# A change to a kernel

A Trainium2 kernel in raw Bass. Each change is traced through the code before it is run; then its result is given, and at the end why.

## The inputs

From the reference program:

~~~python
kernel_name = 'mk_dlrm_tower_d1_rec_r8_8ad175'
~~~

The reference program's inputs, by name, type and shape:

~~~text
dense_ctx: float32 [1024, 16]
ids: int32 [1024, 39]
tbl_0: float32 [12500, 16]
tbl_1: float32 [125000, 16]
tbl_2: float32 [125000, 16]
tbl_3: float32 [1250, 16]
tbl_4: float32 [1250, 16]
tbl_5: float32 [1250, 16]
tbl_6: float32 [1250, 16]
tbl_7: float32 [1250, 16]
tbl_8: float32 [12500, 16]
tbl_9: float32 [125000, 16]
tbl_10: float32 [12500, 16]
tbl_11: float32 [12500, 16]
tbl_12: float32 [1250, 16]
tbl_13: float32 [1000, 16]
tbl_14: float32 [1250, 16]
tbl_15: float32 [12500, 16]
tbl_16: float32 [12500, 16]
tbl_17: float32 [125000, 16]
tbl_18: float32 [125000, 16]
tbl_19: float32 [125000, 16]
tbl_20: float32 [1000, 16]
tbl_21: float32 [1000, 16]
tbl_22: float32 [125000, 16]
tbl_23: float32 [1250, 16]
tbl_24: float32 [125000, 16]
tbl_25: float32 [1000, 16]
tbl_26: float32 [12500, 16]
tbl_27: float32 [125000, 16]
tbl_28: float32 [125000, 16]
tbl_29: float32 [125000, 16]
tbl_30: float32 [125000, 16]
tbl_31: float32 [1250, 16]
tbl_32: float32 [1250, 16]
tbl_33: float32 [1250, 16]
tbl_34: float32 [1000, 16]
tbl_35: float32 [1250, 16]
tbl_36: float32 [1250, 16]
tbl_37: float32 [125000, 16]
tbl_38: float32 [125000, 16]
W_top1: float32 [400, 512]
b_top1: float32 [512]
W_top2: float32 [512, 256]
b_top2: float32 [256]
W_top3: float32 [256, 1]
L0_rec_f0: float32 [1521, 128]
L0_rec_f1: float32 [4992, 128]
L0_rec_f2: float32 [4992, 128]
~~~

## The kernel

This version passes the check below. Parts that the changes do not touch are left out, as marked.

~~~python
from contextlib import ExitStack
import concourse.bass as bass
from concourse import mybir
F32 = mybir.dt.float32
F32R = mybir.dt.float32r
I32 = mybir.dt.int32
ALU = mybir.AluOpType
ACT = mybir.ActivationFunctionType
AX = mybir.AxisListType
P = 128
B, NF, D = 1024, 39, 16
M = 128
BT = B // P
QG = 4
GB = P // QG
GN = GB * D
JT = GN // P
TB = P // D
TPB = QG * JT
NG = QG * BT
NT = TPB * BT
FC = NF + 1
SHIFTS = NF // 2 + 1
BLK = P // NF
KT = SHIFTS // BLK
FAR = BLK * KT
K0 = KT + 1
SEL = BLK * NF
ROW_PARTS = [(0, NF), (NF, NF), (2 * NF, NF), (SEL, P - SEL)]
EXTRA = P - SEL
FAR_TILES, FAR_FIELD = 4, NF - FAR
ROWS = [P - k if k < FAR_TILES else SEL for k in range(KT)]
FIRST_ROWS = [SEL] * KT + [2 * NF]
SPLIT = (1, 3)
COPIES = [2 if k in SPLIT else 1 for k in range(KT)]
LEFT_FIELD, LEFT_PARTNER, LEFT_RUNS = EXTRA, EXTRA + FAR, 4
LEFT_N = FAR_FIELD - LEFT_FIELD
LEFT_PAIRS = LEFT_RUNS * LEFT_N
# ... lines 39 to 46 stand in the diff
BANKS = 6
FUSED = (1, 3, 6, 9)
SCALED = tuple(c for c in range(CH) if c not in FUSED)
# ... lines 50 to 52 left out
PLACE = {c: 4 * i + (3 if i >= NSC // 2 else 0) for i, c in enumerate(SCALED)}
PLACES = 4 * NSC + 3
FUSE = {1: 1, 3: 5, 6: 9, 9: 14}
R0, R1 = 13, 17
NST = 17
# ... lines 58 to 90 stand in the diff
    return {u: n for n, u in enumerate(uses)}
def sum_bank_uses():
    uses = [("sum", 0)]
    for g in range(NG):
        bt, q = divmod(g, QG)
        if q and bt:
            uses.append(("l2", bt - 1, q - 1))
# ... lines 98 to 106 left out
def bank_uses():
    uses = []
# ... lines 109 to 117 left out
    bt, q = divmod(g, QG)
    return bt - 2 if q == 0 and bt >= 2 else None
RING_USE, READ_BY = ring_uses()
BANK_USES = bank_uses()
BANK = {u: n % BANKS for n, u in enumerate(BANK_USES)}
BANK_PREVIOUS = {u: BANK_USES[n - BANKS] for n, u in enumerate(BANK_USES) if n >= BANKS}
S_USE = small_bank_uses()
C_USE = sum_bank_uses()
# ... lines 126 to 139 stand in the diff
        def sb(name, shape, dt=F32):
            return ctx.enter_context(nc.sbuf_tensor(name, shape, dt))
        def ps(name, cols=512):
            return ctx.enter_context(nc.psum_tensor(name, [P, cols], F32))
        def sem(name):
            return ctx.enter_context(nc.semaphore(name))
        f1_high = sb("f1_high", [P, NF, M], F32R)
# ... lines 147 to 149 left out
        f0_left = sb("f0_left", [LEFT, M], F32R)
        w1_sb = sb("w1_sb", [P, 3, 512])
        w1_dense = sb("w1_dense", [P, 512])
        w2_sb = sb("w2_sb", [P, 4, 256])
        w3_sb = sb("w3_sb", [P, 2])
        b1_sb = sb("b1_sb", [P, 4])
        b2_sb = sb("b2_sb", [P, 2])
        ident = sb("ident", [P, P])
# ... lines 158 to 164 stand in the diff
        base = sb("base", [P, 2, GN])
        base_left, left_pairs = sb("base_left", [LEFT, GN]), sb("left_pairs", [LEFT, GN])
        left_x = sb("left_x", [LEFT, GN], F32R)
        shifted = sb("shifted", [P, KT - 1, GN])
        pairs = sb("pairs", [P, RING, GN])
        cur0_high = sb("cur0_high", [P, 2, GN], F32R)
# ... lines 171 to 176 left out
        G = sb("G", [P, 2 * FC * P])
# ... lines 178 to 180 left out
        left_f0 = G[0:LEFT, FC * P + (K0 + 1) * M:FC * P + (K0 + 3) * M].rearrange("p (i m) -> p i m", m=M)
        z0 = sb("z0", [P, 3 * P])
        z_dense = sb("z_dense", [P, B])
        h1 = sb("h1", [P, 4, P])
        h2 = sb("h2", [P, 2, P])
        y = h1[0:1, 0, :]
        z2 = h2[:, 0, :]
        y_col = block[:, 0:BT - 1]
# ... lines 189 to 196 stand in the diff
        f1_in, f1_high_ready, f1_ready = [sem(f"f1_in{i}") for i in range(3)], sem("f1_high_ready"), sem("f1_ready")
# ... lines 198 to 208 stand in the diff
        first_pairs, pairs_ready = sem("first_pairs"), sem("pairs_ready")
        cur0_summed, cur0_high_ready, cur0_ready = sem("cur0_summed"), sem("cur0_high_ready"), sem("cur0_ready")
        c_read = sem("c_read")
        y_filled, scaled, acc_steps = sem("y_filled"), sem("scaled"), sem("acc_steps")
        s_filled, s_read, block_made = sem("s_filled"), sem("s_read"), sem("block_made")
        g_read, half_ready = sem("g_read"), sem("half_ready")
        l2_filled = sem("l2_filled")
        last_read = sem("last_read")
        m1_filled, m2_filled, m3_filled, y_ready = sem("m1_filled"), sem("m2_filled"), sem("m3_filled"), sem("y_ready")
        t1_filled, t1_read, t2_filled, t2_read, t3_filled = (
            sem("t1_filled"), sem("t1_read"), sem("t2_filled"), sem("t2_read"), sem("t3_filled"))
# ... lines 220 to 223 left out
        FAR_RUNS = []
# ... lines 225 to 230 left out
        F0_EXT, F0_LOADS = 3, 2 * (2 * BLK - 1) + 2 + 2 * len(FAR_RUNS)
# ... lines 232 to 256 left out
        def load_left_f0(eng):
            for j in range(3):
                for r in range(LEFT_RUNS):
                    row = j * LEFT_PAIRS + r * LEFT_N
                    u, v = LEFT_FIELD, LEFT_PARTNER + r
                    eng.dma_start(left_f0[row:row + LEFT_N, 0, :], f0_rows(u, v, LEFT_N)).then_inc(left_f0_in, 16)
                    eng.dma_start(left_f0[row:row + LEFT_N, 1, :], f0_rows(v, u, LEFT_N)).then_inc(left_f0_in, 16)
        def y_bank(use):
            return Y[:, 512 * BANK[use]:512 * (BANK[use] + 1)]
        def bank(t, c):
            return y_bank(("chunk", t, c))
        def g_bank(n, r):
            if r < 2:
                return (S, C)[r][:]
# ... lines 271 to 340 stand in the diff
                    sp.dma_start(left_pairs[rows_j, :], left_pairs[0:LEFT_PAIRS, :]).then_inc(left_copied, 16)
                if g == 3:
                    sp.dma_start(f2_sb[:], f2.rearrange("(f g) m -> g f m", g=M)).then_inc(f2_in, 16)
                    sp.dma_start(w1_sb[:], w1[0:3 * P, :].rearrange("(k p) n -> p k n", p=P)).then_inc(mlp_in, 16)
                    sp.wait_ge(dense_zero, 2)
                    sp.dma_start(w1_dense[0:D, :], w1[3 * P:3 * P + D, :]).then_inc(mlp_in, 16)
                    sp.dma_start(w2_sb[:], w2.rearrange("(k p) n -> p k n", p=P)).then_inc(mlp_in, 16)
# ... lines 348 to 358 left out
            sp.wait_ge(y_out, 32)
        @blk.gpsimd
        def _(pool):
            pool.memset(ident[:], 0.0).then_inc(consts_made, 1)
            pool.memset(block[:], 1.0).then_inc(consts_made, 1)
            pool.wait_ge(consts_made, 2)
            pool.affine_select(out=ident[:], in_=ident[:], compare_op=ALU.not_equal, fill=1.0, base=0,
                               pattern=[[-1, P]], channel_multiplier=1).then_inc(consts_made, 1)
            pool.affine_select(out=block[:], in_=block[:], compare_op=ALU.is_ge, fill=0.0, base=0,
                               pattern=[[-D, TB]], channel_multiplier=1).then_inc(block_ready, 1)
# ... lines 369 to 389 stand in the diff
                if g >= 2:
                    pool.wait_ge(s_filled, S_USE["G", g - 2] + 1)
                for i in range(RB):
                    ins = pool.tensor_scalar(x_block[:, q % 2, :, i * FC:(i + 1) * FC], x_col[:, q, :, :],
                                             half_block[:, i:i + 1], None, ALU.mult)
                ins.then_inc(block_made, 1)
            def pair(g, k):
                z = RING_USE[g, k]
# ... lines 398 to 428 stand in the diff
            for g in range(NG):
                bt, q = divmod(g, QG)
                for j in range(JT):
                    t = JT * g + j
# ... lines 433 to 440 stand in the diff
                                left_products(g + 1)
                            elif ks[i] == "low":
                                left_low(g + 1)
# ... lines 444 to 451 stand in the diff
                        spread(g + 1)
        @blk.scalar
        def _(act):
            lo = 0
            for i, hi in enumerate(f1_cuts):
                act.dma_start(f1_raw[:, lo * M:hi * M].rearrange("p (f m) -> p f m", m=M),
                              f1.rearrange("(f g) m -> g f m", g=M)[:, lo:hi, :]).then_inc(f1_in[i], 16)
                lo = hi
            act.dma_start(dense_sb, dense.rearrange("(t p) c -> p t c", p=P)).then_inc(dense_in, 16)
            lo = 0
            for i, hi in enumerate(f1_cuts):
                act.wait_ge(f1_in[i], 16)
                act.activation(f1_high[:, lo:hi, :].rearrange("p f m -> p (f m)"), f1_raw[:, lo * M:hi * M],
                               ACT.Copy).then_inc(f1_high_ready, 1)
                lo = hi
            for h in range(2):
                act.wait_ge(dense_filled, h + 1)
                if h == 0:
# ... lines 470 to 499 stand in the diff
                               S[:, 0:JT * 2 * NF].rearrange("p (j f) -> p j f", j=JT)[:, :, 0:NF],
                               ACT.Copy).then_inc(s_read, 1)
            def split_cur0(g):
# ... lines 503 to 510 stand in the diff
                tiles = g_tiles(n)
                b0, nj = TB * (tiles[0] % TPB), len(tiles)
                to = g_half(tiles[0] // TPB)[:, :, b0:b0 + TB * nj].rearrange("p f (j r i) -> p r j i f", r=RT, i=RB)
                return act.activation(to[:, r, :, :, :],
                                      g_bank(n, r)[:, 0:nj * RB * FC].rearrange("p (j i f) -> p j i f", i=RB, f=FC),
                                      ACT.Copy)
            def read_g_banks(n):
                act.wait_ge(s_filled, S_USE["G", n] + 1)
# ... lines 519 to 522 left out
            def scale_chunk(t, c):
# ... lines 524 to 527 left out
                for i, f in enumerate(CH_F[c]):
                    ins = act.activation(scaled_x[:, :, PLACE[c] + i], where[:, i * M:(i + 1) * M], ACT.Copy,
                                         scale=x_col[:, t // JT % QG, t % JT, f:f + 1])
                ins.then_inc(scaled, 1)
            def relu1(bt, where, done):
                act.wait_ge(m1_filled, bt + 1)
                for m in range(4):
                    ins = act.activation(h1[:, m, :], where[:, m * P:(m + 1) * P], ACT.Relu, bias=b1_sb[:, m:m + 1])
                ins.then_inc(done, 1)
            def relu2(bt, where, done):
                act.wait_ge(m2_filled, bt + 1)
                for m in range(2):
                    ins = act.activation(h2[:, m, :], where[:, m * P:(m + 1) * P], ACT.Relu, bias=b2_sb[:, m:m + 1])
                ins.then_inc(done, 1)
            def read_y(bt, where, done):
# ... lines 543 to 553 stand in the diff
                    t = JT * g + j
                    with_mlp = mlp is not None and j == 0
                    for c in range(CH):
                        if c in SCALED:
                            scale_chunk(t, c)
# ... lines 559 to 571 stand in the diff
                        if g == NG - 1 and CH * j + c == AT_LAST_G - 2:
# ... lines 573 to 578 stand in the diff
            act.wait_ge(s_filled, S_USE["G", NG] + 1)
            read_g(NG, 0).then_inc(s_read, 1)
            read_g(NG, 2).then_inc(g_read, 1)
            relu2(BT - 2, late, last_read)
            read_y(BT - 2, late, last_read)
# ... lines 584 to 594 left out
        def _(dve):
# ... lines 596 to 604 left out
            for r, k, end in ((P, 0, FAR_TILES), (SEL, FAR_TILES, KT), (2 * NF, KT, K0)):
                dve.tensor_tensor(f0_sum[0:r, k:end, :], f0_sum[0:r, k:end, :], f0_mirror[0:r, k:end, :],
                                  ALU.add).then_inc(f0_ready, 1)
            lo = 0
            for i, hi in enumerate(f1_cuts):
                dve.wait_ge(f1_high_ready, i + 1)
                dve.tensor_tensor(f1_low[:, lo:hi, :].rearrange("p f m -> p (f m)"), f1_raw[:, lo * M:hi * M],
                                  f1_high[:, lo:hi, :].rearrange("p f m -> p (f m)").bitcast(F32),
# ... lines 613 to 644 stand in the diff
                                  ALU.subtract).then_inc(cur0_ready, 1)
                dve.tensor_reduce(z0[:, GB * g % (3 * P):GB * g % (3 * P) + GB],
                                  C[:].rearrange("p (b d) -> p b d", d=D), AX.X, ALU.add).then_inc(c_read, 1)
            def layer2_read(bt, part):
                z = z2
                dve.wait_ge(l2_filled, L2_PARTS * bt + part + 1)
                if part == 0:
                    dve.tensor_copy(z, C[:, 0:P]).then_inc(c_read, 1)
                else:
                    dve.wait_ge(c_read, C_USE["l2", bt, part])
                    dve.tensor_tensor(z, C[:, 0:P], z, ALU.add).then_inc(c_read, 1)
            def fuse(t, c):
                q, j = t // JT % QG, t % JT
                dve.wait_ge(y_filled, CH * t + c + 1)
                for i, f in enumerate(CH_F[c]):
# ... lines 660 to 666 left out
                    else:
# ... lines 668 to 672 left out
                        dve.scalar_tensor_tensor(to, src, x, acc, ALU.mult, ALU.add).then_inc(acc_steps, 1)
            def tile(t, g, q, j):
                n0 = NST * t
                fuse(t, FUSED[0])
# ... lines 677 to 683 stand in the diff
                dve.tensor_reduce(scaled_x[:, :, FIRST_SUM], scaled_x[:, :, 0:HALF],
                                  AX.X, ALU.add).then_inc(acc_steps, 1)
                fuse(t, FUSED[3])
                dve.wait_ge(scaled, NSC * t + NSC)
                dve.wait_ge(acc_steps, n0 + R1 - 1)
                if t >= CUR1_RING:
# ... lines 690 to 708 stand in the diff
            for r in (1, 3):
                dve.tensor_copy(last_b[:, r, :, :], g_bank(NG, r)[:, 0:RB * FC].rearrange("p (i f) -> p i f", f=FC))\
                   .then_inc(c_read if r == 1 else g_read, 1)
            dve.wait_ge(l2_filled, L2_PARTS * (BT - 1) + 1)
            dve.tensor_copy(z2, C[:, 0:P]).then_inc(c_read, 1)
        @blk.tensor
        def _(pe):
            pe.wait_ge(consts_made, 3)
            pe.wait_ge(dense_in, 16)
            for t in range(BT):
                ins = pe.matmul(Y[0:D, (4 + t // 4) * 512 + (t % 4) * P:(4 + t // 4) * 512 + (t % 4 + 1) * P],
                                dense_sb[:, t, :], ident[:], start=True, stop=True)
                if t % 4 == 3:
                    ins.then_inc(dense_filled, 1)
            def s_free(use):
                if S_BEFORE[use]:
                    pe.wait_ge(s_read, S_BEFORE[use])
                if X_BEFORE[use]:
# ... lines 727 to 745 stand in the diff
                ins.then_inc(s_filled, 1)
# ... lines 747 to 763 stand in the diff
            def bank_free(use):
                previous = BANK_PREVIOUS.get(use)
                if previous and previous[0] == "G":
                    _, n, r = previous
                    pe.wait_ge(g_read, 2 * n + r - 1)
                elif previous:
                    _, t, c = previous
# ... lines 771 to 774 left out
            def g_products(n):
# ... lines 776 to 780 left out
                tiles = g_tiles(n)
                pe.wait_ge(acc_steps, NST * (tiles[-1] + 1))
                pe.wait_ge(block_made, tiles[0] // JT + 1)
                for i, t in enumerate(tiles):
                    for r in (1, 2, 3, 0):
                        b = slice(r * RB * D, (r + 1) * RB * D)
                        ins = pe.matmul(g_bank(n, r)[:, i * RB * FC:(i + 1) * RB * FC], cur1[b, t % CUR1_RING, :],
                                        x_block[b, t // JT % 2, t % JT, :], start=True, stop=True)
                ins.then_inc(s_filled, 1)
            def layer2(bt, fs, first, end):
                half = g_half(bt)
                for f in fs:
                    ins = pe.matmul(C[:, 0:P], f2_sb[:, f, :], half[:, f, :], start=f == first, stop=f == end - 1)
                if fs[-1] == end - 1:
                    ins.then_inc(l2_filled, 1)
            def mlp1(bt, ms, where):
                cols = slice(P * bt, P * (bt + 1))
                for m in ms:
# ... lines 799 to 802 left out
                    ins = pe.matmul(where[:, w], w1_sb[:, 2, w], z2, start=False, stop=True)
                if ms[-1] == 3:
                    ins.then_inc(m1_filled, 1)
            def mlp2(where):
                for m in range(2):
                    for k in range(4):
                        ins = pe.matmul(where[:, m * P:(m + 1) * P], w2_sb[:, k, m * P:(m + 1) * P], h1[:, k, :],
                                        start=k == 0, stop=k == 3)
                ins.then_inc(m2_filled, 1)
            def mlp3(where):
                for k in range(2):
                    ins = pe.matmul(where[:, 0:1], h2[:, k, :], w3_sb[:, k:k + 1], start=k == 0, stop=k == 1)
                ins.then_inc(m3_filled, 1)
            def chunk(t, c):
                bank_free(("chunk", t, c))
                g, j = divmod(t, JT)
                lo, hi = CH_F[c][0], CH_F[c][-1] + 1
# ... lines 820 to 827 left out
            pe.wait_ge(dense_read, 2)
            pe.wait_ge(warm, 1)
# ... lines 830 to 849 stand in the diff
                    t = JT * g + j
                    if s == 0:
                        pe.wait_ge(cur0_ready, g + 1)
                        if g == QG + 1:
# ... lines 854 to 856 left out
                    if q and bt and s < len(L2_SLICES):
                        if s == 0:
                            pe.wait_ge(s_read, S_BEFORE["G", QG * bt - 1] + 1)
# ... lines 860 to 862 left out
                    if mlp is not None and j == 0:
# ... lines 864 to 868 left out
                            pe.wait_ge(c_read, C_USE["mlp", mlp, 1])
                            mlp2(C[:])
# ... lines 871 to 887 stand in the diff
                return pe.matmul(tail_bank(m), w[:, m * P:(m + 1) * P], z, start=start, stop=stop)
            def tail_first(m):
                tail1(m, w1_dense, z_dense[:, cols], True, False)
                tail1(m, w1_sb[:, 0, :], z0[:, P * (bt % 3):P * (bt % 3 + 1)], False, False)
            pe.wait_ge(g_read, 2 * NG)
            pe.wait_ge(c_read, C_USE["l2", BT - 2, L2_PARTS - 1] + 1)
# ... lines 894 to 946 left out
~~~

## The check

Each version is built for the chip and then run in the instruction-level simulator with its race detector on. The run must end, and the outputs must be finite and agree with the reference within bounds. A version can fail by a data race, a semaphore race, a deadlock, NaN or inf, wrong values, a read of memory that it has not written, or a refusal by the build. The simulator fills memory that was never written with NaN and refuses most reads of bytes that still belong to an earlier tile.

## Change 1, to the kernel above

~~~diff
--- before.py
+++ after.py
@@ -39,8 +39,9 @@
 LEFT = 3 * LEFT_PAIRS
 LEFT_COPIES = 2 * LEFT_RUNS + 4
 RING = 3
+FIRST = 2
 def ring_uses():
-    uses = [(0, k) for k in range(K0)] + [(g, k) for g in range(1, NG) for k in range(KT)]
+    uses = [(g, k) for g in range(NG) for k in range(K0 if g < FIRST else KT)]
     return {u: n for n, u in enumerate(uses)}, [K0 * g + k for g, k in uses]
 CH = 10
 CH_F = [range(4 * c, min(4 * c + 4, NF)) for c in range(CH)]
@@ -58,33 +59,40 @@
 SLOTS = JT * CH
 AT_SUM = [13 + 3 * k for k in range(K0)]
 AT_MLP2 = 5
-AT_X = (5, 15, 19, 23)
 AT_LEFT_HIGH = 24
 RT = 4
 RB = TB // RT
 AT_G, AT_LAST_G = CH + 2, SLOTS - 2
-CUR1_RING = JT + 2
+CUR1_RING = JT + 1
 AT_SCALARS = SLOTS - 1
 L2_PARTS = 3
 L2_F = NF // L2_PARTS
 L2_SLICES = [range(0, 4), range(4, 7), range(7, 10), range(10, 13)]
-EARLY = 16
-FIRST_EARLY = 4
-AHEAD = 10
+EARLY = 10
 LAST_FIELDS, WARM_PRODUCTS = 5, 22
 def g_tiles(n):
     if n < NG - 1:
         return range(JT * n, JT * (n + 1))
     return range(NT - JT, NT - 1) if n == NG - 1 else range(NT - 1, NT)
+def rows_in(bt):
+    return P - GB if bt == 0 else P
+def at_x(g):
+    bt, q = divmod(g, QG)
+    if g == 0:
+        return 0, (28, 30, 32, 34)
+    if q != 2 or bt + 1 == BT:
+        return None, ()
+    return bt + 1, (30, 32, 34, 36) if bt == 0 else (5, 15, 19, 23)
 def small_bank_uses():
-    uses = [("scalars", 0), ("scalars", 1)]
+    uses = [("scalars", 0)]
     for g in range(NG):
-        bt, q = divmod(g, QG)
-        for j in range(JT):
-            if g and j == AT_G // CH:
-                uses.append(("G", g - 1))
-            if q == 2 and bt + 1 < BT:
-                uses.append(("x", bt + 1, j))
+        bt, places = at_x(g)
+        events = [(s, ("x", bt, i)) for i, s in enumerate(places)]
+        if g:
+            events.append((AT_G, ("G", g - 1)))
+        uses += [u for _, u in sorted(events)]
+        if g == 0:
+            uses.append(("scalars", 1))
         if g + 2 < NG:
             uses.append(("scalars", g + 2))
     uses += [("G", NG - 1), ("G", NG)]
@@ -126,14 +134,14 @@
 X_BEFORE = {u: sum(v[0] == "x" and S_USE[v] < n for v in S_USE) for u, n in S_USE.items()}
 S_BEFORE = {u: n - X_BEFORE[u] for u, n in S_USE.items()}
 def gathers_in_tile(t):
-    if t < TPB - AHEAD:
-        n, tiles = NF - EARLY, TPB - AHEAD
-        return 1, range(EARLY + n * t // tiles, EARLY + n * (t + 1) // tiles)
-    step, u = divmod(t + AHEAD, TPB)
-    u, tiles = u - 2, TPB - 2
-    if step + 1 >= BT or u < 0:
-        return None
-    return step + 1, range(NF * u // tiles, NF * (u + 1) // tiles)
+    for bt in range(1, BT):
+        at = TPB * (bt - 1)
+        lo, hi = {1: (4, 10), 2: (11, at + 6)}.get(bt, (at - 8, at + 6))
+        if lo <= t < hi:
+            first = EARLY if bt == 1 else 0
+            n, u = NF - first, t - lo
+            return bt, range(first + n * u // (hi - lo), first + n * (u + 1) // (hi - lo))
+    return None
 def build(nc, dense, ids, tables, w1, b1, w2, b2, w3, f0, f1, f2, out):
     ctx = ExitStack()
     with ctx:
@@ -158,7 +166,8 @@
         block = sb("block", [P, TB])
         half_block = sb("half_block", [P, RB])
         warm_mark = sb("warm_mark", [1, 2])
-        ids_sb = sb("ids_sb", [P, BT, NF], I32)
+        ids_first, ids_rest = sb("ids_first", [GB, NF], I32), sb("ids_rest", [P - GB, NF], I32)
+        ids_sb = sb("ids_sb", [P, BT - 1, NF], I32)
         rows = sb("rows", [P, NF * D])
         rows_seq = sb("rows_seq", [P, D, P])
         x_seq = sb("x_seq", [P, 2, P, D])
@@ -189,8 +198,9 @@
         Y = ps("Y", BANKS * 512)
         S = ps("S")
         C = ps("C")
-        ids_in = sem("ids_in")
-        gathered, last_gathered = sem("gathered"), sem("last_gathered")
+        ids_first_in, ids_rest_in, ids_in = sem("ids_first_in"), sem("ids_rest_in"), sem("ids_in")
+        gathered, first_gathered, last_gathered = sem("gathered"), sem("first_gathered"), sem("last_gathered")
+        rest_gathered = sem("rest_gathered")
         consts_made, block_ready, ones_set = sem("consts_made"), sem("block_ready"), sem("ones_set")
         mirror_zero, f0_in, f0_ready = sem("mirror_zero"), sem("f0_in"), sem("f0_ready")
         f0_extended, warm = sem("f0_extended"), sem("warm")
@@ -198,11 +208,11 @@
         f2_in, dense_in, mlp_in = sem("f2_in"), sem("dense_in"), sem("mlp_in")
         dense_zero = sem("dense_zero")
         dense_filled, dense_read = sem("dense_filled"), sem("dense_read")
-        first_filled, first_read, rest_read = sem("first_filled"), sem("first_read"), sem("rest_read")
+        first_filled, first_read = sem("first_filled"), sem("first_read")
         first_rows, rows_taken, x_read = sem("first_rows"), sem("rows_taken"), sem("x_read")
         based = [sem("based_even"), sem("based_odd")]
         copied = [sem(f"copied{k}") for k in range(1, KT)]
-        pool_copied = sem("pool_copied")
+        far_copied = sem("far_copied")
         left_f0_in, left_f0_ready = sem("left_f0_in"), sem("left_f0_ready")
         left_copied, left_made, left_high_ready = sem("left_copied"), sem("left_made"), sem("left_high_ready")
         left_low_ready = sem("left_low_ready")
@@ -271,70 +281,88 @@
             return y_bank(("G", n, r)) if n < NG else bank(NT - 1, CH - 4 + r)
         def x_cols(bt, q):
             return x_seq[:, bt % 2, :, :].rearrange("p b d -> p (b d)")[:, GN * q:GN * (q + 1)]
+        def first_x(h):
+            n = D // 2
+            return (x_seq[:, 0, 0:GB, n * h:n * (h + 1)],
+                    Y[:, n * h * GB:n * (h + 1) * GB].rearrange("p (d b) -> p b d", d=n))
         def g_half(bt):
             return G[:, (bt % 2) * (FC * P):(bt % 2 + 1) * (FC * P)].rearrange("p (f b) -> p f b", b=P)
         late = y_bank(("G", NG - 1, 3))
         def tail_bank(m):
             return (y_bank(("G", NG - 1, 2)), bank(NT - 1, 6), bank(NT - 1, 7), late)[m][:, 0:P]
         by_dim = rows[:].rearrange("p (f d) -> p d f", d=D)
-        def row_part(lo, n, f=0):
-            return rows_seq[:, :, lo + f:lo + n], by_dim[:, :, f:n]
+        def row_part(lo, n, f=0, rows_n=P):
+            return rows_seq[0:rows_n, :, lo + f:lo + n], by_dim[0:rows_n, :, f:n]
         FIRST_STEPS = len(ROW_PARTS) + 3
         def base_copy(eng, g, j):
             off = -KT * j % NF
             eng.dma_start(base[j * NF:(j + 1) * NF, g % 2, :], x_cols(*divmod(g, QG))[off:off + NF, :])\
                .then_inc(based[g % 2], 16)
-        POOL_COPY, POOL_COPIES = KT - 1, 3
         def shift_copy(eng, g, k):
-            done = pool_copied if g == 0 and k == POOL_COPY else copied[k - 1]
             cols = x_cols(*divmod(g, QG))
-            r = FIRST_ROWS[k] if g == 0 or k in SPLIT else ROWS[k]
-            eng.dma_start(shifted[0:r, k - 1, :], cols[k:k + r, :]).then_inc(done, 16)
-            if g and k in SPLIT:
-                eng.dma_start(shifted[r:ROWS[k], k - 1, :], cols[k + r:k + ROWS[k], :]).then_inc(done, 16)
-        def far_copies(eng):
-            cols = x_cols(0, 0)
+            r = FIRST_ROWS[k] if g < FIRST or k in SPLIT else ROWS[k]
+            eng.dma_start(shifted[0:r, k - 1, :], cols[k:k + r, :]).then_inc(copied[k - 1], 16)
+            if g >= FIRST and k in SPLIT:
+                eng.dma_start(shifted[r:ROWS[k], k - 1, :], cols[k + r:k + ROWS[k], :]).then_inc(copied[k - 1], 16)
+        def far_copies(eng, g):
+            cols = x_cols(*divmod(g, QG))
             for j, v in enumerate((FAR, FAR + 1 - KT)):
-                eng.dma_start(left_pairs[NF * j:NF * (j + 1), :], cols[v:v + NF, :]).then_inc(pool_copied, 16)
+                eng.dma_start(left_pairs[NF * j:NF * (j + 1), :], cols[v:v + NF, :]).then_inc(far_copied, 16)
+        def copied_by(g, k):
+            return 16 * (g + 1 if g < FIRST else FIRST + COPIES[k] * (g - FIRST + 1))
+        def based_by(g):
+            return 16 * (BLK + (BLK + 1) * (g // FIRST))
         blk = ctx.enter_context(nc.Block())
         @blk.sync
         def _(sp):
-            sp.dma_start(ids_sb[:], ids.rearrange("(t p) f -> p t f", p=P)).then_inc(ids_in, 16)
+            sp.dma_start(ids_first[:], ids[0:GB, :]).then_inc(ids_first_in, 16)
+            sp.dma_start(ids_rest[:], ids[GB:P, :]).then_inc(ids_rest_in, 16)
+            sp.dma_start(ids_sb[:], ids[P:B, :].rearrange("(t p) f -> p t f", p=P)).then_inc(ids_in, 16)
             sp.wait_ge(ids_in, 16)
             extend_f0(sp)
             sp.wait_ge(f0_extended, 16 * F0_EXT)
             load_f0(sp)
-            sp.wait_ge(first_read, 4)
-            for j in (0, 1):
-                base_copy(sp, 0, j)
+            sp.wait_ge(first_read, 2)
+            base_copy(sp, 0, 0)
             for k in (2, 4):
                 shift_copy(sp, 0, k)
-            for g in range(1, NG):
+            far_copies(sp, 0)
+            load_left_f0(sp)
+            sp.wait_ge(x_read, JT)
+            sp.wait_ge(first_pairs, K0)
+            for j in range(BLK):
+                base_copy(sp, 1, j)
+            for k in range(1, KT):
+                shift_copy(sp, 1, k)
+            far_copies(sp, 1)
+            for g in range(FIRST, NG):
                 bt, q = divmod(g, QG)
-                if bt == 0:
-                    sp.wait_ge(rest_read, 4)
-                elif q == 0:
-                    sp.wait_ge(x_read, JT * bt)
+                if q == 0:
+                    sp.wait_ge(x_read, JT * (bt + 1))
                 cols = x_cols(bt, q)
-                if g >= 3:
-                    sp.wait_ge(pairs_ready, KT * (g - 2))
+                if g >= 2 * FIRST:
+                    sp.wait_ge(pairs_ready, KT * (g - 2 * FIRST + 1))
                 else:
-                    sp.wait_ge(first_pairs, K0)
+                    sp.wait_ge(first_pairs, K0 * (g - FIRST + 1))
                 for j in range(BLK):
                     base_copy(sp, g, j)
                 sp.dma_start(base[SEL:P, g % 2, :], cols[FAR_FIELD:FAR_FIELD + EXTRA, :]).then_inc(based[g % 2], 16)
                 for k in range(1, KT):
-                    if g >= 2:
-                        sp.wait_ge(pairs_ready, KT * (g - 2) + k + 1)
+                    if g > FIRST:
+                        sp.wait_ge(pairs_ready, KT * (g - FIRST - 1) + k + 1)
+                    else:
+                        sp.wait_ge(first_pairs, K0 * (g - 1) + k + 1)
                     shift_copy(sp, g, k)
-                if g >= 2:
-                    sp.wait_ge(left_low_ready, g - 1)
+                if g > FIRST:
+                    sp.wait_ge(left_low_ready, g - FIRST)
+                else:
+                    sp.wait_ge(first_pairs, K0 * FIRST)
                 for r in range(LEFT_RUNS):
                     rows_r = slice(LEFT_N * r, LEFT_N * (r + 1))
                     f, v = LEFT_FIELD, LEFT_PARTNER + r
                     sp.dma_start(base_left[rows_r, :], cols[f:f + LEFT_N, :]).then_inc(left_copied, 16)
                     sp.dma_start(left_pairs[rows_r, :], cols[v:v + LEFT_N, :]).then_inc(left_copied, 16)
-                sp.wait_ge(left_copied, 16 * (LEFT_COPIES * (g - 1) + 2 * LEFT_RUNS))
+                sp.wait_ge(left_copied, 16 * (LEFT_COPIES * (g - FIRST) + 2 * LEFT_RUNS))
                 for j in (1, 2):
                     rows_j = slice(j * LEFT_PAIRS, (j + 1) * LEFT_PAIRS)
                     sp.dma_start(base_left[rows_j, :], base_left[0:LEFT_PAIRS, :]).then_inc(left_copied, 16)
@@ -369,21 +397,24 @@
             pool.wait_ge(block_ready, 1)
             pool.affine_select(out=block[:], in_=block[:], compare_op=ALU.is_ge, fill=0.0, base=D - 1,
                                pattern=[[D, TB]], channel_multiplier=-1).then_inc(block_ready, 1)
-            def gather(bt, fs):
+            def gather(out, index, bt, f, done):
+                pool.indirect_dma_start(
+                    out=out[:, f * D:(f + 1) * D], out_offset=None, in_=tables[f],
+                    in_offset=bass.IndirectOffsetOnAxis(ap=index[:, f:f + 1], axis=0),
+                ).then_inc(done, 16)
+            def gather_rows(bt, fs):
                 for f in fs:
-                    pool.indirect_dma_start(
-                        out=rows[:, f * D:(f + 1) * D], out_offset=None, in_=tables[f],
-                        in_offset=bass.IndirectOffsetOnAxis(ap=ids_sb[:, bt, f:f + 1], axis=0),
-                    ).then_inc(last_gathered if bt == 0 and f >= NF - LAST_FIELDS else gathered, 16)
+                    gather(rows[:], ids_sb[:, bt - 1, :], bt, f, gathered)
             def take_rows(bt, j):
                 if j == 0:
-                    pool.wait_ge(gathered, 16 * (NF * (bt + 1) - LAST_FIELDS))
-                    if bt > 1:
+                    if bt:
+                        pool.wait_ge(gathered, 16 * NF * bt)
                         pool.wait_ge(s_filled, S_USE["x", bt - 1, JT - 1] + 1)
                     else:
-                        pool.wait_ge(first_filled, 4)
+                        pool.wait_ge(rest_gathered, 16 * NF)
+                        pool.wait_ge(first_filled, 2)
                 lo, n = ROW_PARTS[j]
-                pool.tensor_copy(*row_part(lo, n)).then_inc(rows_taken, 1)
+                pool.tensor_copy(*row_part(lo, n, 0, rows_in(bt))).then_inc(rows_taken, 1)
             def spread(g):
                 bt, q = divmod(g, QG)
                 pool.wait_ge(s_read, S_BEFORE["scalars", g] + 1)
@@ -398,31 +429,37 @@
                 r = ROWS[k]
                 pool.wait_ge(cur0_summed, READ_BY[z - RING] + 1)
                 if k == 0:
-                    pool.wait_ge(based[g % 2], 16 * (BLK + 1) * (g // 2 + 1) - (0 if g % 2 else 16))
+                    pool.wait_ge(based[g % 2], based_by(g))
                     shift = x_cols(*divmod(g, QG))[0:r, :]
                 else:
-                    pool.wait_ge(copied[k - 1], 16 * (COPIES[k] * g + (0 if k == POOL_COPY else 1)))
+                    pool.wait_ge(copied[k - 1], copied_by(g, k))
                     shift = shifted[0:r, k - 1, :]
                 pool.tensor_tensor(pairs[0:r, z % RING, :], shift, base[0:r, g % 2, :], ALU.mult)\
                     .then_inc(pairs_ready, 1)
             def left_products(g):
-                pool.wait_ge(left_copied, 16 * LEFT_COPIES * g)
+                pool.wait_ge(left_copied, 16 * LEFT_COPIES * (g - FIRST + 1))
                 pool.tensor_tensor(left_pairs[:], left_pairs[:], base_left[:], ALU.mult).then_inc(left_made, 1)
             def left_low(g):
                 n = LEFT_PAIRS
-                pool.wait_ge(left_high_ready, g)
+                pool.wait_ge(left_high_ready, g - FIRST + 1)
                 pool.tensor_tensor(left_x[0:n, :], left_pairs[0:n, :], left_x[0:n, :].bitcast(F32), ALU.subtract)\
                     .then_inc(left_low_ready, 1)
+            pool.wait_ge(ids_first_in, 16)
+            early = NF - LAST_FIELDS
+            for f in range(early):
+                gather(rows[0:GB, :], ids_first[:], 0, f, first_gathered)
+            pool.memset(warm_mark[:], 0.0).then_inc(warm, 1)
+            for f in range(early, NF):
+                gather(rows[0:GB, :], ids_first[:], 0, f, last_gathered)
+            pool.wait_ge(first_rows, FIRST_STEPS)
+            pool.wait_ge(ids_rest_in, 16)
+            for f in range(NF):
+                gather(rows[0:P - GB, :], ids_rest[:], 0, f, rest_gathered)
+            for j in range(len(ROW_PARTS)):
+                take_rows(0, j)
+            pool.wait_ge(rows_taken, len(ROW_PARTS))
             pool.wait_ge(ids_in, 16)
-            gather(0, range(NF - LAST_FIELDS))
-            pool.memset(warm_mark[:], 0.0).then_inc(warm, 1)
-            gather(0, range(NF - LAST_FIELDS, NF))
-            pool.wait_ge(first_rows, FIRST_STEPS)
-            gather(1, range(FIRST_EARLY))
-            pool.wait_ge(first_read, 4)
-            shift_copy(pool, 0, POOL_COPY)
-            far_copies(pool)
-            gather(1, range(FIRST_EARLY, EARLY))
+            gather_rows(1, range(EARLY))
             pool.wait_ge(ones_set, 1)
             pool.wait_ge(half_ready, 1)
             spread(0)
@@ -433,8 +470,8 @@
                     now = gathers_in_tile(t)
                     fs = list(now[1]) if now else []
                     if now and now[0] > 1 and now[1][0] == 0:
-                        pool.wait_ge(rows_taken, len(ROW_PARTS) * (now[0] - 1))
-                    ks = ((0, 1, 2), (3, 4, 5), ("left", "low"), ())[j] if g + 1 < NG else ()
+                        pool.wait_ge(rows_taken, len(ROW_PARTS) * now[0])
+                    ks = ((0, 1, 2), (3, 4, 5), ("left", "low"), ())[j] if FIRST <= g + 1 < NG else ()
                     for i in range(max(len(ks), len(fs))):
                         if i < len(ks):
                             if ks[i] == "left":
@@ -444,8 +481,11 @@
                             else:
                                 pair(g + 1, ks[i])
                         if i < len(fs):
-                            gather(now[0], fs[i:i + 1])
-                    if q == 1 and j >= 2 and bt + 1 < BT:
+                            gather_rows(now[0], fs[i:i + 1])
+                    if bt == 0 and q == 2 and j == 2:
+                        for part in range(len(ROW_PARTS)):
+                            take_rows(1, part)
+                    if bt and q == 1 and j >= 2 and bt + 1 < BT:
                         for part in ((0, 1), (2, 3))[j - 2]:
                             take_rows(bt + 1, part)
                     if j == JT - 1 and g + 1 < NG:
@@ -470,30 +510,23 @@
                     act.wait_ge(dense_zero, 1)
                 act.activation(z_dense[0:D, h * 512:(h + 1) * 512], Y[0:D, (4 + h) * 512:(5 + h) * 512],
                                ACT.Copy).then_inc(dense_read, 1)
-            act.wait_ge(f0_extended, 16 * F0_EXT)
-            load_left_f0(act)
             early = NF - LAST_FIELDS
-            act.wait_ge(gathered, 16 * early)
-            act.activation(*row_part(0, early), ACT.Copy).then_inc(first_rows, 1)
+            act.wait_ge(first_gathered, 16 * early)
+            act.activation(*row_part(0, early, 0, GB), ACT.Copy).then_inc(first_rows, 1)
             act.wait_ge(last_gathered, 16 * LAST_FIELDS)
-            act.activation(*row_part(0, NF, early), ACT.Copy).then_inc(first_rows, 1)
-            for i in (0, 2):
-                act.wait_ge(first_filled, i + 1)
-                act.activation(x_seq[:, 0, 0:GB, 4 * i:4 * i + 4],
-                               Y[:, 512 * i:512 * (i + 1)].rearrange("p (d b) -> p b d", d=4)[:, 0:GB, :],
-                               ACT.Copy).then_inc(first_read, 1)
-            act.wait_ge(first_read, 4)
-            base_copy(act, 0, 2)
-            for k in (1, 3):
+            act.activation(*row_part(0, NF, early, GB), ACT.Copy).then_inc(first_rows, 1)
+            act.wait_ge(first_filled, 1)
+            act.activation(*first_x(0), ACT.Copy).then_inc(first_read, 1)
+            act.wait_ge(first_read, 2)
+            for j in (1, 2):
+                base_copy(act, 0, j)
+            for k in (1, 3, 5):
                 shift_copy(act, 0, k)
-            for i in range(4):
-                act.activation(x_seq[:, 0, GB:P, 4 * i:4 * i + 4],
-                               Y[:, 512 * i:512 * (i + 1)].rearrange("p (d b) -> p b d", d=4)[:, GB:P, :],
-                               ACT.Copy).then_inc(rest_read, 1)
             def read_transposes(bt, i):
+                n = rows_in(bt)
                 act.wait_ge(s_filled, S_USE["x", bt, i] + 1)
-                act.activation(x_seq[:, bt % 2, :, 4 * i:4 * i + 4],
-                               S[:].rearrange("p (d b) -> p b d", d=4), ACT.Copy).then_inc(x_read, 1)
+                act.activation(x_seq[:, bt % 2, P - n:P, 4 * i:4 * i + 4],
+                               S[:, 0:4 * n].rearrange("p (d b) -> p b d", d=4), ACT.Copy).then_inc(x_read, 1)
             def read_scalars(g):
                 act.wait_ge(s_filled, S_USE["scalars", g] + 1)
                 act.activation(x_col[:, g % QG, :, 0:NF],
@@ -503,8 +536,8 @@
                 act.wait_ge(cur0_summed, K0 * (g + 1))
                 act.activation(cur0_high[:, g % 2, :], C[:], ACT.Copy).then_inc(cur0_high_ready, 1)
             def left_high(g):
-                act.wait_ge(left_made, g)
-                if g >= 2:
+                act.wait_ge(left_made, g - FIRST + 1)
+                if g > FIRST:
                     act.wait_ge(cur0_summed, K0 * g)
                 act.activation(left_x[:], left_pairs[:], ACT.Copy).then_inc(left_high_ready, 1)
             def read_g(n, r):
@@ -543,11 +576,11 @@
                 act.wait_ge(m3_filled, bt + 1)
                 act.activation(y_col[:, bt:bt + 1], where[:, 0:1], ACT.Copy).then_inc(done, 1)
             read_scalars(0)
-            read_scalars(1)
             split_cur0(0)
             for g in range(NG):
                 bt, q = divmod(g, QG)
                 mlp = mlp_in_group(g)
+                x_bt, x_places = at_x(g)
                 if mlp == 0:
                     act.wait_ge(mlp_in, 96)
                 for j in range(JT):
@@ -559,13 +592,13 @@
                         if c == 1:
                             if g and j == AT_G // CH:
                                 read_g_banks(g - 1)
-                            if j == JT - 1 and g + 1 < NG:
+                            if j == JT - 1 and FIRST <= g + 1 < NG:
                                 split_cur0(g + 1)
                             if with_mlp:
                                 relu1(mlp, C[:], c_read)
-                        if CH * j + c in AT_X and q == 2 and bt + 1 < BT:
-                            read_transposes(bt + 1, AT_X.index(CH * j + c))
-                        if CH * j + c == AT_LEFT_HIGH and g + 1 < NG:
+                        if CH * j + c in x_places:
+                            read_transposes(x_bt, x_places.index(CH * j + c))
+                        if CH * j + c == AT_LEFT_HIGH and FIRST <= g + 1 < NG:
                             left_high(g + 1)
                         if c == AT_MLP2 and with_mlp:
                             relu2(mlp, C[:], c_read)
@@ -573,6 +606,9 @@
                             read_g_banks(NG - 1)
                     if with_mlp:
                         read_y(mlp, C[:], c_read)
+                    if j == JT - 1 and g == 0:
+                        read_scalars(1)
+                        split_cur0(1)
                     if j == JT - 1 and g + 2 < NG:
                         read_scalars(g + 2)
             relu1(BT - 2, late, last_read)
@@ -613,32 +649,35 @@
                                   ALU.subtract).then_inc(f1_ready, 1)
                 lo = hi
             early = NF - LAST_FIELDS
-            dve.wait_ge(gathered, 16 * early)
+            dve.wait_ge(first_gathered, 16 * early)
             for lo, n in ((NF, early), (2 * NF, early), (SEL, P - SEL)):
-                dve.tensor_copy(*row_part(lo, n)).then_inc(first_rows, 1)
+                dve.tensor_copy(*row_part(lo, n, 0, GB)).then_inc(first_rows, 1)
             dve.wait_ge(last_gathered, 16 * LAST_FIELDS)
             for lo in (NF, 2 * NF):
-                dve.tensor_copy(*row_part(lo, NF, early)).then_inc(first_rows, 1)
-            for i in (1, 3):
-                dve.wait_ge(first_filled, i + 1)
-                dve.tensor_copy(x_seq[:, 0, 0:GB, 4 * i:4 * i + 4],
-                                Y[:, 512 * i:512 * (i + 1)].rearrange("p (d b) -> p b d", d=4)[:, 0:GB, :])\
-                   .then_inc(first_read, 1)
-            for k in range(K0):
-                r = FIRST_ROWS[k]
-                if k >= RING:
-                    dve.wait_ge(cur0_summed, k - RING + 1)
-                if k == 0:
-                    dve.wait_ge(first_read, 4)
-                    dve.wait_ge(based[0], 16 * BLK)
-                    shift = x_cols(0, 0)[0:r, :]
-                else:
-                    if k >= POOL_COPY:
-                        dve.wait_ge(pool_copied, 16 * POOL_COPIES)
+                dve.tensor_copy(*row_part(lo, NF, early, GB)).then_inc(first_rows, 1)
+            dve.wait_ge(first_filled, 2)
+            dve.tensor_copy(*first_x(1)).then_inc(first_read, 1)
+            def make_pairs(g):
+                for k in range(K0):
+                    r, z = FIRST_ROWS[k], RING_USE[g, k]
+                    if z >= RING:
+                        dve.wait_ge(cur0_summed, READ_BY[z - RING] + 1)
+                    if k == 0:
+                        if g:
+                            dve.wait_ge(x_read, JT)
+                        else:
+                            dve.wait_ge(first_read, 2)
+                        dve.wait_ge(based[g], based_by(g))
+                        shift = x_cols(0, g)[0:r, :]
+                    elif k < KT:
+                        dve.wait_ge(copied[k - 1], copied_by(g, k))
+                        shift = shifted[0:r, k - 1, :]
                     else:
-                        dve.wait_ge(copied[k - 1], 16)
-                    shift = shifted[0:r, k - 1, :] if k < KT else left_pairs[0:r, :]
-                dve.tensor_tensor(pairs[0:r, k % RING, :], shift, base[0:r, 0, :], ALU.mult).then_inc(first_pairs, 1)
+                        dve.wait_ge(far_copied, 32 * (g + 1))
+                        shift = left_pairs[0:r, :]
+                    dve.tensor_tensor(pairs[0:r, z % RING, :], shift, base[0:r, g, :], ALU.mult)\
+                       .then_inc(first_pairs, 1)
+            make_pairs(0)
             def split_cur0(g):
                 dve.wait_ge(cur0_high_ready, g + 1)
                 dve.tensor_tensor(cur0_low[:, g % 2, :], C[:], cur0_high[:, g % 2, :].bitcast(F32),
@@ -677,7 +716,7 @@
                 fuse(t, FUSED[1])
                 if j == 0 and q and g >= QG:
                     layer2_read(g // QG - 1, q - 1)
-                if j == JT - 1 and g + 1 < NG:
+                if j == JT - 1 and FIRST <= g + 1 < NG:
                     split_cur0(g + 1)
                 fuse(t, FUSED[2])
                 dve.wait_ge(scaled, NSC * t + NSC // 2)
@@ -690,19 +729,22 @@
                     dve.wait_ge(s_filled, S_USE["G", (t - CUR1_RING) // JT] + 1)
                 dve.tensor_reduce(cur1[:, t % CUR1_RING, :], scaled_x[:, :, FIRST_SUM:PLACES],
                                   AX.X, ALU.add).then_inc(acc_steps, 1)
-            dve.wait_ge(left_f0_in, 16 * 6 * LEFT_RUNS)
-            dve.tensor_tensor(left_f0[:, 0, :], left_f0[:, 0, :], left_f0[:, 1, :], ALU.add).then_inc(left_f0_ready, 1)
-            dve.wait_ge(left_f0_ready, 1)
-            dve.tensor_copy(f0_left[:], left_f0[:, 0, :]).then_inc(left_f0_ready, 1)
-            dve.wait_ge(left_f0_ready, 2)
-            dve.tensor_tensor(f0_left[64:LEFT, :], left_f0[64:LEFT, 0, :], f0_left[64:LEFT, :].bitcast(F32),
-                              ALU.subtract).then_inc(left_f0_ready, 1)
-            dve.wait_ge(left_f0_ready, 3)
-            dve.tensor_copy(f0_left[64:2 * LEFT_PAIRS, :], left_f0[64:2 * LEFT_PAIRS, 0, :]).then_inc(left_f0_ready, 1)
             split_cur0(0)
             for g in range(NG):
                 for j in range(JT):
                     tile(JT * g + j, g, g % QG, j)
+                if g == 0:
+                    make_pairs(1)
+                    dve.wait_ge(left_f0_in, 16 * 6 * LEFT_RUNS)
+                    dve.tensor_tensor(left_f0[:, 0, :], left_f0[:, 0, :], left_f0[:, 1, :], ALU.add).then_inc(left_f0_ready, 1)
+                    dve.wait_ge(left_f0_ready, 1)
+                    dve.tensor_copy(f0_left[:], left_f0[:, 0, :]).then_inc(left_f0_ready, 1)
+                    dve.wait_ge(left_f0_ready, 2)
+                    dve.tensor_tensor(f0_left[64:LEFT, :], left_f0[64:LEFT, 0, :], f0_left[64:LEFT, :].bitcast(F32),
+                                      ALU.subtract).then_inc(left_f0_ready, 1)
+                    dve.wait_ge(left_f0_ready, 3)
+                    dve.tensor_copy(f0_left[64:2 * LEFT_PAIRS, :], left_f0[64:2 * LEFT_PAIRS, 0, :]).then_inc(left_f0_ready, 1)
+                    split_cur0(1)
             dve.wait_ge(s_filled, S_USE["G", NG] + 1)
             b0 = TB * (TPB - 1)
             last_b = g_half(BT - 1)[:, :, b0:b0 + TB].rearrange("p f (r i) -> p r i f", i=RB)
@@ -727,19 +769,18 @@
                     pe.wait_ge(x_read, X_BEFORE[use])
             def transposes(bt, i):
                 s_free(("x", bt, i))
-                pe.wait_ge(rows_taken, len(ROW_PARTS) * bt)
+                pe.wait_ge(rows_taken, len(ROW_PARTS) * (bt + 1))
+                b = rows_in(bt)
                 for n in range(4):
-                    ins = pe.transpose(S[:, n * P:(n + 1) * P], rows_seq[:, 4 * i + n, :], ident[:])
+                    ins = pe.transpose(S[:, n * b:(n + 1) * b], rows_seq[0:b, 4 * i + n, :], ident[0:b, 0:b])
                 ins.then_inc(s_filled, 1)
             def scalars(g):
                 bt, q = divmod(g, QG)
                 s_free(("scalars", g))
                 if g == 0:
-                    pe.wait_ge(first_read, 4)
-                elif g < QG:
-                    pe.wait_ge(rest_read, 4)
+                    pe.wait_ge(first_read, 2)
                 else:
-                    pe.wait_ge(x_read, JT * bt)
+                    pe.wait_ge(x_read, JT * (bt + 1))
                 for j in range(JT):
                     ins = pe.transpose(S[:, j * 2 * NF:(j + 1) * 2 * NF],
                                        x_cols(bt, q)[0:2 * NF, j * P:(j + 1) * P], ident[0:2 * NF, 0:2 * NF])
@@ -747,17 +788,17 @@
             def cur0_sum(g, k):
                 if k == 0 and g:
                     pe.wait_ge(c_read, C_USE["sum", g])
-                if g and k == KT:
-                    pe.wait_ge(left_low_ready, g)
-                    if g == 1:
+                if g >= FIRST and k == KT:
+                    pe.wait_ge(left_low_ready, g - FIRST + 1)
+                    if g == FIRST:
                         pe.wait_ge(left_f0_ready, 4)
                     w, x = f0_left[:], left_x[:]
                 else:
-                    if g:
-                        pe.wait_ge(pairs_ready, KT * (g - 1) + k + 1)
+                    if g >= FIRST:
+                        pe.wait_ge(pairs_ready, KT * (g - FIRST) + k + 1)
                         r = ROWS[k]
                     else:
-                        pe.wait_ge(first_pairs, k + 1)
+                        pe.wait_ge(first_pairs, K0 * g + k + 1)
                         r = FIRST_ROWS[k]
                     w, x = f0_sum[0:r, k, :], pairs[0:r, RING_USE[g, k] % RING, :]
                 pe.matmul(C[:], w, x, start=k == 0, stop=k == K0 - 1).then_inc(cur0_summed, 1)
@@ -830,20 +871,19 @@
             for _ in range(WARM_PRODUCTS):
                 pe.matmul(Y[:, 4 * 512:4 * 512 + P], ident[:], ident[:], start=True, stop=True)
             pe.wait_ge(first_rows, FIRST_STEPS)
-            for i in range(4):
-                for n in range(4):
-                    ins = pe.transpose(Y[:, 512 * i + n * P:512 * i + (n + 1) * P], rows_seq[:, 4 * i + n, :], ident[:])
-                ins.then_inc(first_filled, 1)
+            for d in range(D):
+                ins = pe.transpose(Y[:, d * GB:(d + 1) * GB], rows_seq[0:GB, d, :], ident[0:GB, 0:GB])
+                if d % (D // 2) == D // 2 - 1:
+                    ins.then_inc(first_filled, 1)
             scalars(0)
             pe.wait_ge(f0_ready, 3)
             for k in range(K0):
                 cur0_sum(0, k)
-            scalars(1)
             pe.wait_ge(f1_ready, len(f1_cuts))
             pe.wait_ge(dense_read, 2)
-            pe.wait_ge(rest_read, 4)
             for g in range(NG):
                 bt, q = divmod(g, QG)
+                x_bt, x_places = at_x(g)
                 mlp = mlp_in_group(g)
                 for s in range(SLOTS):
                     j, c = divmod(s, CH)
@@ -871,17 +911,22 @@
                         if c == 9:
                             pe.wait_ge(c_read, C_USE["mlp", mlp, 2])
                             mlp3(C[:])
-                    if s in AT_X and q == 2 and bt + 1 < BT:
-                        transposes(bt + 1, AT_X.index(s))
+                    if s in x_places:
+                        transposes(x_bt, x_places.index(s))
                     if s == AT_G and g:
                         g_products(g - 1)
                     if s == AT_LAST_G and g == NG - 1:
                         g_products(g)
-                    if s in AT_SUM and g + 1 < NG:
+                    if s in AT_SUM and FIRST <= g + 1 < NG:
                         cur0_sum(g + 1, AT_SUM.index(s))
-                    if s == AT_SCALARS and g + 2 < NG:
+                    if s == AT_SCALARS and 0 < g and g + 2 < NG:
                         scalars(g + 2)
                     chunk(t, c)
+                if g == 0:
+                    scalars(1)
+                    for k in range(K0):
+                        cur0_sum(1, k)
+                    scalars(2)
             bt, t = BT - 1, NT - 1
             cols = slice(P * bt, P * (bt + 1))
             def tail1(m, w, z, start, stop):
~~~

### Trace

1. The diff, in order.
   - `FIRST = 2` and `ring_uses`: groups 0 and 1 take 7 ring uses each, later groups 6.
   - `at_x` and `small_bank_uses`: the order of uses of bank S. `CUR1_RING` goes from 6 to 5.
   - `gathers_in_tile`: new tile windows for the gathers.
   - `ids_first`, `ids_rest` and a smaller `ids_sb`. New semaphores `first_gathered`, `rest_gathered`, `far_copied`, `ids_first_in`, `ids_rest_in`.
   - `first_x`: the first transposes go into `Y[:, 0:512]`. Sync queue: copies for groups 0 and 1.
   - Pool: first gathers on 32 rows, the rest on 96, changed `take_rows`, `left_products` from group 2.
   - Scalar: `first_x(0)`, `read_transposes` with `rows_in`. Vector: `first_x(1)`, `make_pairs`, `left_f0` work after group 0.
   - Tensor: small transposes, `scalars(1)`, `cur0_sum(1, k)` and `scalars(2)` after group 0.

2. Ring and sums. (0,k) are uses 0..6, (1,k) 7..13, (2,k) 14..19, (3,0) 20. `READ_BY` is 7g+k. For (1,0), z-3=4 gives `cur0_summed >= 5`. For (3,0), z-3=17 is (2,3), with `READ_BY` 17, so 18 is awaited; that is sum (2,3), issued at slot 22 of group 1. For (3,5), use 22 is (3,2), issued at slot 19 of group 2. Each reader precedes its writer, and no cycle appears.

3. Bank S. The list gives scalars 0; x(0,0..3); scalars 1; scalars 2; G0; scalars 3; G1; x(1,0..3); scalars 4. Tensor issues x(0,i) at slots 28, 30, 32, 34, then `scalars(1)`, seven sums, `scalars(2)`. Scalar reads at the same slots, then `read_scalars(1)` and `read_scalars(2)`. In group 6 slots 5, 12, 15, 19, 23 sort x, G, x, x, x, which the slot loop matches. The last x(1,3) is read at slot 36 of group 2, before `scalars(4)` waits `x_read >= 8` at slot 39. The counts agree.

4. `cur1` with five slots. Tile 5 overwrites slot 0 and waits for G0, issued at slot 12 of group 1, before chunk 2 of tile 5. G0 needs tiles 0..3 only. Tile 9 waits for G1 at slot 12 of group 2. Tile 127 uses slot 2, last held by tile 122, and waits for G30. Neither a cycle nor an overwrite results.

5. Gathers. Windows are 4..9 for step 1, 11..21 for step 2, 24..37 for step 3, 40..53 for step 4. Pool writes `rows[0:32]`, then waits `first_rows >= 7`: Scalar gives 2 and Vector 3+2, so 7. The 96-row gathers follow, `take_rows(0)` waits 16*39, and step 1 gathers wait `rows_taken >= 4`. Tile 10 runs `take_rows(1)` with `gathered >= 624`: 10 fields early plus 29 in tiles 4..9 gives 39. Tile 11 waits `rows_taken >= 8`. Step 2 finishes in tile 21 and is taken in tiles 22 and 23. Could `rows_seq` be overwritten under the first transposes? `first_filled >= 2` closes that.

6. Copies. `based_by` is 48, 48, 112, 112 for groups 0..3: three copies, then four. Base slot 0 is rewritten for group 2 only after `first_pairs >= 7`, slot 1 for group 3 after 14, and slot 0 for group 4 after `pairs_ready >= 6`. Shift copies of group 2 wait `7+k+1`. `far_copied` reaches 32 then 64. `left_pairs` is taken over after `first_pairs >= 14`, and for group 3 after `left_low_ready >= 1`. Each overwrite has its wait.

7. `left_f0` loads are now on the sync queue after `f0_extended`; Vector waits all 24 completions after group 0. The region is in the second half of `G`, whose results start in step 1, while group 1 writes the first half. `f0_left` is read first in group 2, behind `left_f0_ready >= 4`. Tensor at group 1 waits `cur0_ready >= 2`; Vector reaches it after `make_pairs(1)`, fed by sync copies that need `x_read >= 4`. No cycle.

8. Shapes. `rows_in(0)` is 96, so four transposes fill S columns 0..383, read as `S[:, 0:4 * n]` into batch rows 32..127. The identity slices are 96 by 96 and 32 by 32. Legal and fully written.

9. The first transposes. `Y[:, d * GB:(d + 1) * GB]` for d=0..15 covers columns 0..511, fp32, 2048 bytes: exactly bank 0. The increment comes at `d % (D // 2) == D // 2 - 1`, thus after d=7 and d=15. Question: who touches bank 0 between the increments? Scalar has `act.wait_ge(first_filled, 1)` and then `first_x(0)`, a read of columns 0..255 on all partitions. Tensor goes straight on with d=8..15, writing columns 256..511 of the same bank and partitions. No wait on `first_read` stands between; the next is in `scalars(0)`, after all sixteen.

10. Do disjoint columns save it? The Trainium skill's PSUM page states that a TensorE write and a ScalarE read in one bank and quadrant collide even at disjoint columns, and that the chip does not arbitrate. Before the change each `first_filled` step was a separate bank, `512 * i`, so Tensor wrote bank 1 while bank 0 was read.

11. A second pair: Vector waits `first_filled >= 2` and reads `Y[:, 256:512]` by `first_x(1)`. Nothing orders it against Scalar's read of columns 0..255. The same page counts two engines reading one bank and quadrant as a collision. Byte ranges are disjoint, so an address-only check would see nothing in either pair.

12. Weighing: counts, rings and buffer reuse close. The remaining fault is the unordered access of Tensor, Scalar and Vector to bank 0 of `Y` in the prologue, met before group 0. Scalar is released after half the transposes, so overlap is likely. The forecast is a PSUM bank conflict; the doubt is whether the detector judges by bank or only by bytes.

Verdict before the run: it fails with a data race (chance of passing: 36 in 100).

### Result

The version failed with a data race.

~~~text
PsumBankConflict: PSUM bank conflict (core 0): Activation READ(Y) and the earlier PE WRITE(Y) both use PSUM bank 0, partitions 0-31, and nothing orders them: the earlier instruction is PE instruction #46 and engine Activation is only synchronized with PE instructions through #38.
Prior Instruction I-13037 :  PE Matmult out=[dt.float32@Y_set+480:[[3072, 128], [1, 32]]] in=[dt.float32@ident_set:[[128, 32], [1, 32]], dt.float32@rows_seq_set+1920:[[2048, 32], [1, 128]]] start_tensor_calc=True stop_tensor_calc=True is_transpose=True tile_size=(32, 128) tile_position=(0, 0)  update:S[first_filled]++1
Current Instruction I-3008 : ACT Activation wait:S[first_filled]>=1 out=[dt.float32@x_seq_set:[[4096, 128], [16, 32], [1, 8]]] in=[dt.float32@Y_set:[[3072, 128], [1, 32], [32, 8]], 0, 1, 0] func=ActivationFunctionType.Copy  update:S[first_read]++1
~~~

## Trying a fix

Steps 9 to 11 found it. I-3008, Activation's `first_x(0)`, is released by `first_filled` at d=7, PE #38. I-13037, PE #46, is d=15, writing from byte offset 480 in the message's element units of bank 0. Separate banks per half cure this and the Scalar and Vector reads.

~~~diff
--- before.py
+++ after.py
@@ -285,5 +285,5 @@
             n = D // 2
             return (x_seq[:, 0, 0:GB, n * h:n * (h + 1)],
-                    Y[:, n * h * GB:n * (h + 1) * GB].rearrange("p (d b) -> p b d", d=n))
+                    Y[:, 512 * h:512 * h + n * GB].rearrange("p (d b) -> p b d", d=n))
         def g_half(bt):
             return G[:, (bt % 2) * (FC * P):(bt % 2 + 1) * (FC * P)].rearrange("p (f b) -> p f b", b=P)
@@ -873,5 +873,6 @@
             pe.wait_ge(first_rows, FIRST_STEPS)
             for d in range(D):
-                ins = pe.transpose(Y[:, d * GB:(d + 1) * GB], rows_seq[0:GB, d, :], ident[0:GB, 0:GB])
+                at = 512 * (d // (D // 2)) + d % (D // 2) * GB
+                ins = pe.transpose(Y[:, at:at + GB], rows_seq[0:GB, d, :], ident[0:GB, 0:GB])
                 if d % (D // 2) == D // 2 - 1:
                     ins.then_inc(first_filled, 1)
~~~

Scalar reads bank 0 while Tensor fills bank 1, and Vector reads only bank 1 after the second increment, so all three pairs are apart. Bank 1 is idle until the chunks, and `scalars(0)` waits `first_read >= 2` before them. Counts stay the same and no space is added. The remaining risk is a later fault in the moved copies, gathers or sums that this early stop hid; their printed waits close. Chance of passing: 80 in 100.

The patched version passed the check.

The run confirms that the check has no complaint once each half of the transposes has its own bank; the patched version was not run on a chip. The patch cures the fault with no added wait, so transposes d=8..15 may still overlap Scalar's read. It gives up only the packing into one bank. The cause's "byte offset 480" is false: 480 counts fp32 elements, which is byte 1920. Tensor and Vector still share bank 1, ordered by `first_filled >= 2`.

## Why change 1 failed

The rule is that two engines on one PSUM bank and quadrant must be ordered, whether or not their columns are disjoint; the message and the Trainium skill's PSUM page both give it. Before the change each increment closed its own bank, `512 * i`. By that page an overlap on a chip raises PSUM_COLLISION and can corrupt the read, so a chip would be harmed too whenever the accesses coincide (not run).

The trace in hindsight. The forecast was right, and steps 9 and 10 decided it. Step 7 has one false phrase, "`f0_left` is read first in group 2": `cur0_sum(2, 6)` is issued at slot 13 + 18 = 31 of group 1; the wait `left_f0_ready >= 4` still covers it. The result settles the doubt of step 12: for two engines in PSUM the detector judges by bank and partitions, not only by bytes. Step 11's pair, Scalar and Vector both reading bank 0, is not named by the message; the patched version does not have it, since Vector reads bank 1.

To carry over. When a change shrinks PSUM outputs and packs them closer, recompute the bank of each part that has its own semaphore increment. If a reader is released after one part, the next part must lie in another bank or quadrant, or wait for that reader.
